# A change to a kernel

A Trainium2 kernel in Tile for eight cores. Each change is traced through the code before it is run; then its result is given, and at the end why.

## The inputs

From the reference program:

~~~python
kernel_name = 'mk_conv_preact_d2_conv_nchw128_r2_985831'
~~~

The reference program's inputs, by name, type and shape, before any split over the cores:

~~~text
x: bfloat16 [16, 64, 64, 64]
L0_conv_w_in: bfloat16 [128, 64]
L0_conv_b_in: bfloat16 [128]
L0_conv_kg_w1: bfloat16 [128, 128]
L0_conv_kg_b1: bfloat16 [128]
L0_conv_kg_w2: bfloat16 [1152, 128]
L0_conv_kg_b2: bfloat16 [1152]
L0_conv_w_out: bfloat16 [64, 128]
L0_conv_b_out: bfloat16 [64]
L1_conv_w_off: bfloat16 [18, 64, 3, 3]
L1_conv_b_off: bfloat16 [18]
L1_conv_w_mask: bfloat16 [9, 64, 3, 3]
L1_conv_b_mask: bfloat16 [9]
L1_conv_w_def: bfloat16 [64, 64, 3, 3]
L1_conv_w_1x1: bfloat16 [64, 91, 1, 1]
L1_conv_b_1x1: bfloat16 [64]
L1_conv_bn_gamma: bfloat16 [64]
L1_conv_bn_beta: bfloat16 [64]
L1_conv_bn_mean: bfloat16 [64]
L1_conv_bn_var: bfloat16 [64]
~~~

## The kernel

This version passes the check below.

~~~python
import contextlib
import numpy as np
import ml_dtypes
import concourse.bass as bass
import concourse.tile as tile
from concourse import mybir
BF = mybir.dt.bfloat16
F32 = mybir.dt.float32
U16 = mybir.dt.uint16
ACT = mybir.ActivationFunctionType
OP = mybir.AluOpType
RNG = 5
MAGIC = 12582912.0
PX = 4096
RING = 6
def input_shard_spec():
    return {"x": (("core_a", "core_b", "hbm"), None, None, None)}
def _first_group(a, ti):
    return (2 * a + ti - 1 - RNG) // 6
def _groups(a, ti):
    lo, hi = 2 * a + ti - 1 - RNG, 2 * a + ti + RNG
    g0 = _first_group(a, ti)
    return [(n, g0 + n) for n in range(3) if 0 <= g0 + n <= 10 and 6 * (g0 + n) <= hi and 6 * (g0 + n) + 5 >= lo]
def _last_group(qd):
    qd = min(qd, 7)
    return max(g for i in range(4) for ti in range(3) for _, g in _groups(4 * qd + i, ti))
def _consts():
    p = np.arange(128)
    bf = ml_dtypes.bfloat16
    ident = np.eye(128)
    sa = np.zeros((32, 128))
    sb = np.zeros((32, 128))
    for lane in range(128):
        b, r, q = lane // 64, lane // 32 % 2, lane % 32
        base = 12 * b + 6 * r
        for hl in range(2):
            sa[base + hl, lane] = 2.0 * (1 + q)
            sb[base + hl, lane] = 2.0 * (1 - q)
            w = 2 if q else 4
            sa[base + w + hl, lane] = -2.0
            sb[base + w + hl, lane] = 2.0
    sa = np.tile(sa, (4, 1))
    sb = np.tile(sb, (4, 1))
    wpk = np.zeros((128, 32))
    for i in range(128):
        wpk[i, (127 - i) // 4] = 16.0 ** ((127 - i) % 4)
    perm = np.zeros((128, 27))
    for t in range(9):
        perm[2 * t, t] = 0.5
        perm[2 * t + 1, 9 + t] = 1.0
        perm[18 + t, 18 + t] = 1.0
    cor = np.zeros((128, 256))
    for t in range(9):
        oob = np.zeros((64, 64))
        for y in range(64):
            for x in range(64):
                oob[y, x] = not (0 <= y + t // 3 - 1 < 64 and 0 <= x + t % 3 - 1 < 64)
        c = np.zeros(256)
        cc = oob[:, [0, 63]].copy()
        cc[0] = 0
        cc[63] = 0
        c[0:128] = -cc.reshape(-1)
        c[128:192] = -oob[0]
        c[192:256] = -oob[63]
        cor[t] = cor[64 + t] = c
    cb = np.concatenate([ident, sa, sb, wpk, perm, cor], axis=1).astype(bf)
    pair = np.where((p[:, None] // 2) == (p[None, :] // 2), 0.5, 0.0)
    a = np.arange(32)
    k = np.arange(9)
    yb = (2 * a[None, :, None] + (p[:, None, None] >= 64) + (k // 3)[None, None, :] - 1) * 0.5 - 0.5
    xb = (p[:, None] % 64) + (k % 3)[None, :] - 1.0
    pg = np.zeros((128, 1))
    for c in range(108):
        pg[c] = 8 * 4369.0 * (c // 6 % 2)
    cf = np.concatenate([pair, yb.reshape(128, -1), xb, pg], axis=1).astype(np.float32)
    cn = np.zeros((3, 32, 9))
    for n in range(3):
        for aa in range(32):
            for kk in range(9):
                cn[n, aa, kk] = 3 * (_first_group(aa, kk // 3) + n) - 1
    cn = np.broadcast_to(cn.reshape(1, -1), (128, 864)).astype(bf)
    return cb, cf, np.ascontiguousarray(cn)
def kernel(tc, ins, outs):
    _body(tc, ins, outs, False)
def _body(tc, ins, outs, solo):
    nc = tc.nc
    pe, dve, act, pool, sp = nc.tensor, nc.vector, nc.scalar, nc.gpsimd, nc.sync
    cb_np, cf_np, cn_np = _consts()
    cb_d = nc.inline_tensor(cb_np, name="c_bf")
    cf_d = nc.inline_tensor(cf_np, name="c_f32")
    cn_d = nc.inline_tensor(cn_np, name="c_cn")
    far_d = nc.dram_tensor("far_tags_scratch", [8, 2, 108, 128], U16)
    tags_d = nc.dram_tensor("tags_scratch", [8, 2, 108, 128], U16)
    pid = None if solo else {e.engine: e.partition_id() for e in (pool, sp)}
    of = outs[0][:, :, :, :].rearrange("b c h w -> (b c) (h w)")
    gat = None if solo else [nc.dram_tensor(f"gathered{q}", [128, 8, 512], BF) for q in range(8)]
    es = contextlib.ExitStack()
    with tc.manual_schedule(engines={mybir.EngineType.PE, mybir.EngineType.Activation, mybir.EngineType.DVE}), es:
        cst = es.enter_context(tc.sbuf_pool(name="cst", bufs=1))
        X1 = cst.tile([128, PX], F32, name="X1")
        G1S = cst.tile([128, 66, 64], BF, name="G1S")
        CB = cst.tile([128, cb_np.shape[1]], BF, name="CB")
        CF = cst.tile([128, cf_np.shape[1]], F32, name="CF")
        CN = cst.tile([128, 3, 288], BF, name="CN")
        ident = CB[:, 0:128]
        SA = CB[:, 128:256]
        SB = CB[:, 256:384]
        WPK = CB[:, 384:416]
        PERM = CB[0:27, 416:443]
        COR = CB[:, 443:699]
        PAIR = CF[:, 0:128]
        YB = CF[:, 128:416].rearrange("p (a k) -> p a k", a=32)
        XB = CF[:, 416:425]
        PG = CF[0:108, 425:426]
        ONE = cst.tile([128, 1], F32, name="ONE")
        NRNG = cst.tile([128, 1], F32, name="NRNG")
        warm_act = cst.tile([128, 1], F32, name="warm_act")
        WD = cst.tile([128, 2, 576], BF, name="WD")
        WOM = cst.tile([128, 64], BF, name="WOM")
        W27 = cst.tile([128, 9, 54], BF, name="W27")
        B54 = cst.tile([128, 54], F32, name="B54")
        EB = cst.tile([128, 32, 2, 64], BF, name="EB")
        OFF = cst.tile([128, 32, 2, 27], F32, name="OFF")
        M = cst.tile([128, 32, 9, 2], F32, name="M")
        TG = [[cst.tile([128, 27, 4, 32], U16, name=f"TG{b}_{s}") for s in range(2)] for b in range(2)]
        RTs = [cst.tile([128, 8, 3, 128], BF, name=f"RT{s}") for s in range(2)]
        ZB = [cst.tile([128, 2, 4, 576], BF, name=f"Z{s}") for s in range(RING)]
        G02 = [ZB[RING - 2 + e][:].rearrange("p b s f -> p (b s f)")[:, 0:4224].rearrange("p (h w) -> p h w", w=64) for e in range(2)]
        with tc.sbuf_pool(name="s1", bufs=1) as s1:
            ps1_cm = tc.psum_pool(name="ps1", bufs=2)
            ps1 = ps1_cm.__enter__()
            def stp(shape, dt, nm):
                return ps1.tile(shape, dt, name=nm, tag="setup")
            X = s1.tile([128, PX], BF, name="X")
            xf = ins["x"][:, :, :, :].rearrange("b c h w -> (b c) (h w)")
            for i in range(4):
                (sp if i % 2 == 0 else act).dma_start(out=X[:, i * 1024:(i + 1) * 1024], in_=xf[:, i * 1024:(i + 1) * 1024])
            sp.dma_start(out=CB[:], in_=cb_d[:, :])
            WI = s1.tile([128, 2, 64], BF, name="WI")
            act.dma_start(out=WI[:, 0, :], in_=ins["L0_conv_w_in"][:, :])
            act.dma_start(out=WI[:, 1, :], in_=ins["L0_conv_w_in"][:, :])
            KW1 = s1.tile([128, 128], BF, name="KW1")
            sp.dma_start(out=KW1[:], in_=ins["L0_conv_kg_w1"][:, :])
            KW2 = s1.tile([128, 9, 128], BF, name="KW2")
            act.dma_start(out=KW2[:], in_=ins["L0_conv_kg_w2"][:, :].rearrange("(c t) h -> c t h", t=9))
            sp.dma_start(out=CF[:], in_=cf_d[:, :])
            cols_b = s1.tile([128, 4], BF, name="cols_b")
            cols = s1.tile([128, 4], F32, name="cols")
            sp.dma_start(out=cols_b[:, 0:1], in_=ins["L0_conv_b_in"][:].unsqueeze(1))
            act.dma_start(out=cols_b[:, 1:2], in_=ins["L0_conv_kg_b1"][:].unsqueeze(1))
            for b in range(2):
                pool.dma_start(out=cols_b[64 * b:64 * b + 64, 2:3], in_=ins["L0_conv_b_out"][:].unsqueeze(1))
            B2 = s1.tile([1, 1152], BF, name="B2")
            sp.dma_start(out=B2[:], in_=ins["L0_conv_kg_b2"][:].unsqueeze(0))
            binr = s1.tile([128, 128], BF, name="binr")
            act.dma_start(out=binr[:], in_=ins["L0_conv_b_in"][:].partition_broadcast(128))
            WOT0 = s1.tile([64, 128], BF, name="WOT0")
            pool.dma_start(out=WOT0[:], in_=ins["L0_conv_w_out"][:, :])
            W27r = s1.tile([27, 576], BF, name="W27r")
            pool.dma_start(out=W27r[0:18, :], in_=ins["L1_conv_w_off"][:, :, :, :].rearrange("k c i j -> k (c i j)"))
            pool.dma_start(out=W27r[18:27, :], in_=ins["L1_conv_w_mask"][:, :, :, :].rearrange("k c i j -> k (c i j)"))
            b27c = s1.tile([27, 1], BF, name="b27c")
            pool.dma_start(out=b27c[0:18, :], in_=ins["L1_conv_b_off"][:].unsqueeze(1))
            pool.dma_start(out=b27c[18:27, :], in_=ins["L1_conv_b_mask"][:].unsqueeze(1))
            W1 = s1.tile([64, 91], BF, name="W1")
            pool.dma_start(out=W1[:], in_=ins["L1_conv_w_1x1"][:, :, :, :].rearrange("o i a b -> o (i a b)"))
            WDF = s1.tile([64, 576], BF, name="WDF")
            pool.dma_start(out=WDF[:], in_=ins["L1_conv_w_def"][:, :, :, :].rearrange("o c i j -> o (c i j)"))
            bnb = s1.tile([64, 5], BF, name="bnb")
            for i, nm in enumerate(["gamma", "beta", "mean", "var"]):
                pool.dma_start(out=bnb[:, i:i + 1], in_=ins["L1_conv_bn_" + nm][:].unsqueeze(1))
            pool.dma_start(out=bnb[:, 4:5], in_=ins["L1_conv_b_1x1"][:].unsqueeze(1))
            pool.dma_start(out=CN[:], in_=cn_d[:, :].rearrange("p (n a) -> p n a", n=3))
            ones = s1.tile([1, 128], BF, name="ones")
            ones9 = s1.tile([128, 1], BF, name="ones9")
            nhalf = s1.tile([128, 1], F32, name="nhalf")
            XP = s1.tile([128, 66, 66], BF, name="XP")
            W1s = s1.tile([64, 192], BF, name="W1s")
            mxn = s1.tile([128, 2], F32, name="mxn")
            dve.memset(nhalf[:], -0.5)
            dve.memset(ONE[:], 1.0)
            dve.memset(NRNG[:], -RNG / 2)
            dve.memset(ones[:], 1.0)
            dve.memset(ones9[:], 1.0)
            dve.memset(mxn[:], 0.0)
            for e in (0, 65):
                dve.memset(XP[:, e, :], 0.0)
                dve.memset(XP[:, :, e:e + 1], 0.0)
                dve.memset(G1S[:, e, :], 0.0)
                for g in G02:
                    dve.memset(g[:, e, :], 0.0)
            dve.memset(G02[0][:, :, 0:1], 0.0)
            dve.memset(G02[1][:, :, 63:64], 0.0)
            pool.memset(W27[:], 0.0)
            pool.memset(W1s[:], 0.0)
            for b in range(2):
                pool.memset(WD[64 * (1 - b):64 * (1 - b) + 64, b, :], 0.0)
            def warm(n):
                wt = ps1.tile([128, 256], F32, name="warm", tag="wo")
                for _ in range(n):
                    pe.matmul(wt[:], lhsT=ident, rhs=CB[:, 0:256], start=True, stop=True)
            def gn_stats(st, nm):
                mv = s1.tile([128, 2], F32, name=nm + "mv")
                dve.bn_aggr(mv[:], st[:].rearrange("p a b -> p (a b)"))
                dve.scalar_tensor_tensor(mv[:, 1:2], mv[:, 0:1], mv[:, 0:1], mv[:, 1:2], op0=OP.mult, op1=OP.add)
                pp = stp([128, 2], F32, nm + "pp")
                pe.matmul(pp[:], lhsT=PAIR, rhs=mv[:], start=True, stop=True)
                warm(25 if nm == "g1" else 20)
                gm = s1.tile([128, 4], F32, name=nm + "gm")
                dve.tensor_copy(gm[:, 0:2], pp[:])
                dve.scalar_tensor_tensor(gm[:, 2:3], gm[:, 0:1], gm[:, 0:1], gm[:, 1:2], op0=OP.mult, op1=OP.subtract)
                dve.tensor_scalar(gm[:, 2:3], gm[:, 2:3], -1.0, 0.0, op0=OP.mult, op1=OP.max)
                dve.tensor_scalar(gm[:, 2:3], gm[:, 2:3], 1e-5, None, op0=OP.add)
                pool.tensor_tensor(gm[:, 2:3], gm[:, 2:3], nhalf[:], op=OP.pow)
                dve.scalar_tensor_tensor(gm[:, 3:4], gm[:, 0:1], -1.0, gm[:, 2:3], op0=OP.mult, op1=OP.mult)
                return mv, gm
            st1 = s1.tile([128, 8, 6], F32, name="st1")
            for i in range(8):
                dve.bn_stats(st1[:, i, :], X[:, 512 * i:512 * i + 512])
            warm(7)
            w_inT = s1.tile([128, 128], F32, name="w_inT")
            t0 = stp([128, 128], BF, "t0")
            pe.transpose(t0[:], WI[:].rearrange("p a b -> p (a b)"), ident)
            act.copy(w_inT[:], t0[:])
            w1T = s1.tile([128, 128], F32, name="w1T")
            t1 = stp([128, 128], BF, "t1")
            pe.transpose(t1[:], KW1[:], ident)
            act.copy(w1T[:], t1[:])
            w2T = s1.tile([128, 9, 128], BF, name="w2T")
            for h in range(2):
                n = 5 - h
                t3 = stp([128, n, 128], BF, "t3")
                for i in range(n):
                    pe.transpose(t3[:, i, :], KW2[:, 5 * h + i, :], ident)
                act.copy(w2T[:, 5 * h:5 * h + n, :], t3[:])
            warm(4)
            w_outT = s1.tile([128, 64], BF, name="w_outT")
            t2 = stp([128, 64], BF, "t2")
            pe.transpose(t2[:], WOT0[:], ident[0:64, 0:64])
            act.copy(w_outT[:], t2[:])
            pool.tensor_copy(cols[:, 0:3], cols_b[:, 0:3])
            bo2 = cols[:, 2:3]
            mv1, gm1 = gn_stats(st1, "g1")
            for b in range(2):
                h = slice(64 * b, 64 * b + 64)
                dve.tensor_scalar(mxn[h, b:b + 1], mv1[h, 0:1], gm1[h, 2:3], gm1[h, 3:4], op0=OP.mult, op1=OP.add)
            for i in range(4):
                dst = XP[:, 1 + 16 * i:17 + 16 * i, 1:65]
                src = X[:, 1024 * i:1024 * i + 1024].rearrange("p (h w) -> p h w", w=64)
                act.activation(dst, src, ACT.Identity, scale=gm1[:, 2:3], bias=gm1[:, 3:4])
            pl = stp([128, 2], F32, "pl")
            pe.matmul(pl[:], lhsT=w_inT[:], rhs=mxn[:], start=True, stop=True)
            pooled = s1.tile([128, 2], F32, name="pooled")
            dve.tensor_scalar(pooled[:], pl[:], cols[:, 0:1], None, op0=OP.add)
            warm(5)
            hp = stp([128, 2], F32, "hp")
            pe.matmul(hp[:], lhsT=w1T[:], rhs=pooled[:], start=True, stop=True)
            hc = s1.tile([128, 2], F32, name="hc")
            dve.tensor_scalar(hc[:], hp[:], cols[:, 1:2], 0.0, op0=OP.add, op1=OP.max)
            warm(6)
            HB = s1.tile([128, 2, 2, 64], BF, name="HB")
            hcb = hc[:].unsqueeze(2).to_broadcast([128, 2, 64])
            dve.tensor_copy(HB[:, 0], hcb)
            dve.tensor_tensor(HB[:, 1], hcb, HB[:, 0], op=OP.subtract)
            Mt = s1.tile([128, 9, 128], BF, name="Mt")
            KBr = s1.tile([128, 9, 128], BF, name="KBr")
            KB = s1.tile([128, 128], BF, name="KB")
            b2v = B2[:].rearrange("p (c t) -> p t c", t=9)
            kps = []
            for i in range(3):
                kp = ps1.tile([128, 3, 128], F32, name="kp", tag=f"y{i % 2}")
                for hl in range(2):
                    pe.matmul(kp[:], lhsT=HB[:, hl].rearrange("p b c -> p (b c)"), rhs=w2T[:, 3 * i:3 * i + 3, :], start=hl == 0, stop=False)
                pe.matmul(kp[:], lhsT=ones[:], rhs=b2v[:, 3 * i:3 * i + 3, :], start=False, stop=True)
                dve.tensor_tensor(Mt[:, 3 * i:3 * i + 3, :], kp[:], w_inT[:].unsqueeze(1).to_broadcast([128, 3, 128]), op=OP.mult)
                kps.append(kp)
            for i in range(3):
                dve.tensor_tensor(KBr[:, 3 * i:3 * i + 3, :], kps[i][:], binr[:].unsqueeze(1).to_broadcast([128, 3, 128]), op=OP.mult)
            for b in range(2):
                sp.dma_start(out=KB[64 * b:64 * b + 9, :], in_=KBr[64 * b:64 * b + 1, :, :])
            mb = s1.tile([128, 2], F32, name="mb")
            st2 = s1.tile([128, 8, 6], F32, name="st2")
            ysl = {}
            def conv(ch):
                ys = [ps1.tile([128, 8, 64], F32, name=f"y{b}", tag=f"y{b}") for b in range(2)]
                for t in range(9):
                    ti, tj = divmod(t, 3)
                    for b in range(2):
                        pe.matmul(ys[b][:], lhsT=Mt[64 * b:64 * b + 64, t, :],
                                  rhs=XP[64 * b:64 * b + 64, 8 * ch + ti:8 * ch + ti + 8, tj:tj + 64], start=t == 0, stop=False)
                if ch == 0:
                    for b in range(2):
                        mp = stp([128, 1], F32, "mp")
                        pe.matmul(mp[:], lhsT=KB[64 * b:64 * b + 9, :], rhs=ones9[64 * b:64 * b + 9, :], start=True, stop=True)
                        dve.tensor_copy(mb[:, b:b + 1], mp[:])
                for b in range(2):
                    kb, rows = KB[64 * b:64 * b + 9, :], slice(64 * b, 64 * b + 9)
                    for e in range(2):
                        if ch == 7 * e:
                            pe.matmul(ys[b][:, 7 * e, :], lhsT=kb, rhs=COR[rows, 128 + 64 * e:192 + 64 * e], start=False, stop=False)
                    pe.matmul(ys[b][:, :, 0:64:63], lhsT=kb, rhs=COR[rows, 16 * ch:16 * ch + 16], start=False, stop=True)
                hms = []
                for b in range(2):
                    hm = s1.tile([128, 512], BF, name="hm", bufs=4)
                    act.activation(hm[:], ys[b][:].rearrange("p a c -> p (a c)"), ACT.Mish, bias=mb[:, b:b + 1])
                    hms.append(hm)
                ysl[ch] = hms
            def proj(ch):
                op_ = ps1.tile([128, 512], F32, name="wo", tag="wo")
                for b in range(2):
                    pe.matmul(op_[64 * b:64 * b + 64, :], lhsT=w_outT[:], rhs=ysl[ch][b][:], start=True, stop=True)
                xs = X1[:, 512 * ch:512 * ch + 512]
                dve.scalar_tensor_tensor(xs, op_[:], bo2, X[:, 512 * ch:512 * ch + 512], op0=OP.add, op1=OP.add)
                dve.bn_stats(st2[:, ch, :], xs)
            bn = s1.tile([64, 8], F32, name="bn")
            W1aT = s1.tile([64, 64], BF, name="W1aT")
            bcol = s1.tile([64, 128], BF, name="bcol")
            ebs = s1.tile([128, 64], BF, name="ebs")
            wdv = WDF[:].rearrange("o (c t) -> o t c", t=9)
            def wprep0():
                pool.tensor_copy(bn[:, 0:5], bnb[:])
                pool.tensor_scalar(bn[:, 5:6], bn[:, 3:4], 1e-5, None, op0=OP.add)
                pool.tensor_tensor(bn[:, 5:6], bn[:, 5:6], nhalf[0:64, :], op=OP.pow)
                pool.tensor_tensor(bn[:, 5:6], bn[:, 5:6], bn[:, 0:1], op=OP.mult)
                pool.tensor_tensor(bn[:, 6:7], bn[:, 4:5], bn[:, 2:3], op=OP.subtract)
                pool.tensor_tensor(bn[:, 6:7], bn[:, 6:7], bn[:, 5:6], op=OP.mult)
                pool.tensor_tensor(bn[:, 6:7], bn[:, 6:7], bn[:, 1:2], op=OP.add)
                pool.tensor_tensor(bn[:, 7:8], bn[:, 5:6], bn[:, 5:6], op=OP.add)
                pool.tensor_copy(bcol[:], bn[:, 6:7].to_broadcast([64, 128]))
                bbc = s1.tile([27, 128], BF, name="bbc")
                pool.tensor_copy(bbc[:], b27c[:].to_broadcast([27, 128]))
                w27p = stp([128, 9, 27], F32, "w27p")
                w27v = W27r[:].rearrange("o (c t) -> o t c", t=9)
                for b in range(2):
                    for t in range(9):
                        pe.matmul(w27p[64 * b:64 * b + 64, t, :], lhsT=w27v[:, t, :], rhs=PERM, start=True, stop=True)
                b54p = stp([128, 27], F32, "b54p")
                pe.matmul(b54p[:], lhsT=bbc[:], rhs=PERM, start=True, stop=True)
                for b in range(2):
                    act.copy(W27[64 * b:64 * b + 64, :, 27 * b:27 * b + 27], w27p[64 * b:64 * b + 64])
                    act.copy(B54[:, 27 * b:27 * b + 27], b54p[:])
                act.activation(W1s[:, 0:64], W1[:, 0:64], ACT.Copy, scale=bn[:, 5:6])
                act.activation(W1s[:, 160:169], W1[:, 64:82:2], ACT.Copy, scale=bn[:, 7:8])
                act.activation(W1s[:, 169:178], W1[:, 65:82:2], ACT.Copy, scale=bn[:, 5:6])
                act.activation(W1s[:, 178:187], W1[:, 82:91], ACT.Copy, scale=bn[:, 5:6])
            def wprep1():
                t5 = stp([128, 2, 64], BF, "t5")
                pe.transpose(t5[0:64, 0, :], W1s[:, 0:64], ident[0:64, 0:64])
                pe.transpose(t5[:, 1, :], W1s[:, 64:192], ident[0:64, 0:64])
                act.copy(W1aT[:], t5[0:64, 0, :])
                act.copy(WOM[:], t5[:, 1, :])
                ebp = stp([128, 64], F32, "ebp")
                pe.matmul(ebp[:], lhsT=bcol[:], rhs=ident[0:64, 0:64], start=True, stop=True)
                act.copy(ebs[:], ebp[:])
                pool.tensor_copy(EB[:].rearrange("p a b o -> p (a b) o"), ebs[:].unsqueeze(1).to_broadcast([128, 64, 64]))
            def wprep2():
                for k0, k1 in ((0, 5), (5, 9)):
                    wp = stp([128, k1 - k0, 64], F32, "wp")
                    for k in range(k0, k1):
                        for b in range(2):
                            pe.matmul(wp[64 * b:64 * b + 64, k - k0, :], lhsT=wdv[:, k, :], rhs=W1aT[:], start=True, stop=True)
                    for b in range(2):
                        h = slice(64 * b, 64 * b + 64)
                        act.copy(WD[h, b, 64 * k0:64 * k1], wp[h].rearrange("p k o -> p (k o)"))
            def zeros():
                for s in range(RING - 2):
                    pool.memset(ZB[s][:, :, 0, :], 0.0)
                for s in range(2):
                    pool.memset(RTs[s][:], 0.0)
                    for b in range(2):
                        pool.memset(TG[b][s][64 * (1 - b):64 * (1 - b) + 64], 0)
            fillers = {1: [zeros], 2: [wprep0], 4: [wprep1], 5: [wprep2]}
            conv(0)
            for ch in range(8):
                if ch < 7:
                    conv(ch + 1)
                for u in fillers.get(ch, []):
                    u()
                proj(ch)
            warm(18)
            _, gm2 = gn_stats(st2, "g2")
            ps1_cm.__exit__(None, None, None)
            ps_o = es.enter_context(tc.psum_pool(name="ps_o", bufs=2, reuse_waits="tile"))
            ps_m = es.enter_context(tc.psum_pool(name="ps_m", bufs=4, reuse_waits="tile"))
            ps_b = es.enter_context(tc.psum_pool(name="ps_b", bufs=2, reuse_waits="tile"))
            cuts = [0, 17, 33, 49, 64]
            sc, bi = gm2[:, 2:3], gm2[:, 3:4]
            x1v = X1[:].rearrange("p (h w) -> p h w", w=64)
            def apply(i):
                src, r = x1v[:, cuts[i]:cuts[i + 1]], slice(1 + cuts[i], 1 + cuts[i + 1])
                act.activation(G1S[:, r, :], src, ACT.Identity, scale=sc, bias=bi)
                dve.tensor_scalar(G02[0][:, r, 1:64], src[:, :, 0:63], sc, bi, op0=OP.mult, op1=OP.add)
                (pool if i >= 1 else dve).tensor_scalar(G02[1][:, r, 0:63], src[:, :, 1:64], sc, bi, op0=OP.mult, op1=OP.add)
            shifted = [G02[0], G1S[:], G02[1]]
            opts = {}
            def off_mm(c):
                opts[c] = opt = (ps_b if c < 2 else ps_o).tile([128, 8, 54], F32, name="opt", tag="pb" if c < 2 else "O")
                for i in range(8):
                    a = 8 * c + i
                    for t in range(9):
                        ti, tj = divmod(t, 3)
                        pe.matmul(opt[:, i, :], lhsT=shifted[tj][:, 2 * a + ti:2 * a + ti + 2, :],
                                  rhs=W27[:, t, :], start=t == 0, stop=t == 8)
            def off_evac(c):
                oc = OFF[:, 8 * c:8 * c + 8]
                dve.tensor_tensor(oc.rearrange("p a b k -> p a (b k)"), opts[c][:], B54[:].unsqueeze(1).to_broadcast([128, 8, 54]), op=OP.add)
            def off_mask(c):
                oc = OFF[:, 8 * c:8 * c + 8]
                act.activation(M[:, 8 * c:8 * c + 8], oc[:, :, :, 18:27].rearrange("p a b k -> p a k b"), ACT.Sigmoid)
            evac_n = [0]
            early = [True]
            def evac(out, in_):
                evac_n[0] += 1
                if not early[0] and evac_n[0] % (3 if evac_n[0] > 80 else 6) == 0:
                    dve.tensor_copy(out, in_)
                else:
                    act.copy(out, in_)
            def zgen_units(g, slot=None):
                zb = ZB[g % RING if slot is None else slot]
                def unit(sl, h, b):
                    def run():
                        j = 3 * g + sl
                        zp = ps_m.tile([128, 288], F32, name="zp", tag="m")
                        pe.matmul(zp[:], lhsT=G1S[:, 1 + 2 * j:3 + 2 * j, :],
                                  rhs=WD[:, b, 288 * h:288 * h + 288], start=True, stop=True)
                        evac(zb[:, b][:, 1 + sl, 288 * h:288 * h + 288], zp[:])
                    return run
                def zero(sl):
                    def run():
                        for b in range(2):
                            pool.memset(zb[:, b][:, 1 + sl, :], 0.0)
                    return run
                us = []
                for sl in range(3):
                    if 3 * g + sl >= 32:
                        us.append(zero(sl))
                    else:
                        us += [unit(sl, h, b) for h in range(2) for b in range(2)]
                return us
            zs, later = [], []
            for g in range(_last_group(0) + 1):
                for at, u in enumerate(zgen_units(g)):
                    (zs if at % 4 < 2 else later).append(u)
            def zpop(k):
                for u in zs[:k]:
                    u()
                del zs[:k]
            for c in range(4):
                apply(c)
        s2 = es.enter_context(tc.sbuf_pool(name="s2", bufs=1, reuse_waits="tile"))
        chunks = [(0, 1), (1, 1), (2, 2), (4, 2), (6, 2)]
        chunk_of = {q: (i, q - q0) for i, (q0, nq) in enumerate(chunks) for q in range(q0, q0 + nq)}
        def prep_units(c, far=None):
            q0, nq = chunks[c] if far is None else (c, 1)
            a0, na = 4 * q0, 4 * nq
            F = 18 * na
            oc = OFF[:, a0:a0 + na]
            mc = M[:, a0:a0 + na].rearrange("p a k b -> p (a k b)")
            RT = RTs[c % 2 if far is None else 1][:, 0:na]
            first = c < 2 or far is not None
            groups = CN[:, :, 9 * a0:9 * a0 + 9 * na] if far is None else far[:]
            td = tags_d if far is None else far_d
            def t_(name, shape, dt=F32):
                return s2.tile([128] + shape, dt, name=name, tag=f"{name}{nq}" if far is None else f"far_{name}", bufs=2 if first and far is None else 1)
            V = {}
            def akb(t):
                return t.rearrange("p (a k b) -> p a k b", a=na, k=9)
            def u_y():
                z, f = t_("z", [F]), t_("f", [F])
                j = t_("j", [2, F], BF)
                dve.tensor_tensor(akb(z[:]), oc[:, :, :, 0:9].rearrange("p a b k -> p a k b"),
                                  YB[:, a0:a0 + na].unsqueeze(3).to_broadcast([128, na, 9, 2]), op=OP.add)
                dve.tensor_scalar(f[:], z[:], MAGIC, MAGIC, op0=OP.add, op1=OP.subtract)
                dve.tensor_tensor(z[:], z[:], f[:], op=OP.subtract)
                dve.scalar_tensor_tensor(j[:, 0], z[:], 0.0, f[:], op0=OP.is_ge, op1=OP.add)
                dve.tensor_copy(j[:, 1], f[:])
                V.update(z=z, j=j)
            def u_w():
                z, VW = V["z"], t_("VW", [F, 2, 3])
                dve.scalar_tensor_tensor(z[:], z[:], -1.0, z[:], op0=OP.mult, op1=OP.max)
                dve.tensor_tensor(VW[:, :, 0, 0], z[:], mc, op=OP.mult)
                dve.scalar_tensor_tensor(VW[:, :, 1, 0], mc, 0.5, VW[:, :, 0, 0], op0=OP.mult, op1=OP.subtract)
                V.update(VW=VW)
            def u_x():
                xc, H4, fx = t_("xc", [F]), t_("H4", [F, 2], BF), t_("fx", [F, 2])
                dve.tensor_tensor(akb(xc[:]), oc[:, :, :, 9:18].rearrange("p a b k -> p a k b"),
                                  XB.unsqueeze(1).unsqueeze(3).to_broadcast([128, na, 9, 2]), op=OP.add)
                for v in range(2):
                    dve.tensor_scalar(H4[:, :, v], xc[:], 32.0 - v, 4.0, op0=OP.is_ge, op1=OP.mult)
                V.update(fx=fx, H4=H4, xc=xc)
            def u_vw():
                VW, fx = V["VW"], V["fx"]
                dve.scalar_tensor_tensor(fx[:], V["H4"][:], -8.0, V["xc"][:].unsqueeze(2).to_broadcast([128, F, 2]), op0=OP.mult, op1=OP.add)
                dve.tensor_tensor(VW[:, :, :, 1:3], VW[:, :, :, 0:1].to_broadcast([128, F, 2, 2]),
                                  fx[:].unsqueeze(2).to_broadcast([128, F, 2, 2]), op=OP.mult)
            def rt(hl):
                return RT.rearrange("p a j (g q) -> p (a j) g q", g=4)[:, :, 0:3, hl:24:2]
            def vwv():
                return V["VW"][:].rearrange("p (a j g b) r i -> p (a j) g (b r i)", a=na, j=3, g=3, b=2)
            def u_hi():
                act.copy(rt(0), vwv())
            def u_om():
                act.copy(RT[:, :, 0:2, 96:114], oc[:, :, :, 0:18])
                act.copy(RT[:, :, 0:2, 114:123], M[:, a0:a0 + na].rearrange("p a k b -> p a b k"))
            def u_lo():
                (dve if first else pool).tensor_tensor(rt(1), vwv(), rt(0), op=OP.subtract)
            def u_t1():
                t1 = t_("t1", [2, 3, 9 * na, 2], BF)
                for r in range(2):
                    (dve if first else pool).tensor_tensor(
                        t1[:, r], V["j"][:, r].rearrange("p (ak b) -> p ak b", b=2).unsqueeze(1).to_broadcast([128, 3, 9 * na, 2]),
                        groups.unsqueeze(3).to_broadcast([128, 3, 9 * na, 2]), op=OP.subtract)
                V.update(t1=t1)
            def u_t2():
                t1, t2 = V["t1"], t_("t2", [2, 3, 9 * na, 2], BF)
                f1 = t1[:].rearrange("p r n c b -> p (r n c b)")
                dve.tensor_scalar(f1, f1, 0.0, None, op0=OP.max)
                dve.scalar_tensor_tensor(t2[:].rearrange("p r n c b -> p (r n c b)"), f1, 3.0, f1, op0=OP.is_le, op1=OP.mult)
                V.update(t2=t2, T=t_("T", [2, 9 * na, 2, 2, 3], BF))
            def u_T(r, v):
                def run():
                    eng = pool if (r, v) in (((0, 0),) if first else ((0, 0), (0, 1), (1, 0))) else dve
                    eng.tensor_tensor(V["T"][:, :, :, r, v, :].rearrange("p b c n -> p c b n"),
                                      V["t2"][:, r].rearrange("p n c b -> p c b n"),
                                      V["H4"][:, :, v].rearrange("p (c b) -> p c b", b=2).unsqueeze(3).to_broadcast([128, 9 * na, 2, 3]), op=OP.add)
                return run
            def u_tag():
                tp = ps_m.tile([108, 2, na, 32], F32, name="tp", tag="m")
                T = V["T"][:].rearrange("p b (a k) r v n -> p b a (k r v n)", k=9)
                for b in range(2):
                    for i in range(na):
                        pe.matmul(tp[:, b, i, :], lhsT=T[:, b, i], rhs=WPK, start=True, stop=True)
                tgs = s2.tile([108, 2, nq, 128], U16, name="tgs", tag=f"tgs{nq}" if far is None else "far_tgs", bufs=2 if far is None else 1)
                act.activation(tgs[:].rearrange("p b q e -> p (b q e)"), tp[:].rearrange("p b a e -> p (b a e)"), ACT.Identity, bias=PG)
                for b in range(2):
                    sp.dma_start(out=td[q0:q0 + nq, b].rearrange("q p e -> p q e"), in_=tgs[:, b])
            Ts = [u_T(r, v) for r in range(2) for v in range(2)]
            return [u_y, u_x, u_t1, u_t2] + Ts + [u_w, u_vw, u_hi, u_om, u_lo, u_tag]
        Rt = {}
        def tag_loads(qd, far=False):
            slot, td = (1, far_d) if far else (qd % 2, tags_d)
            for x0, x1, v in ((1, 32, 0), (0, 1, 1)):
                for b in range(2):
                    tg = TG[b][slot]
                    for r in range(2):
                        src = td[qd, b].rearrange("(k r v n) e -> r v k (n e)", k=9, r=2, v=2)
                        lo = 64 * b + 32 * r
                        sp.dma_start(out=tg[lo + x0:lo + x1].rearrange("p (k n) t e -> p k (n t e)", k=9),
                                     in_=src[r, v].partition_broadcast(x1 - x0))
        def r_units(qd, far=False):
            rt_, at = (RTs[1], 0) if far else (RTs[chunk_of[qd][0] % 2], 4 * chunk_of[qd][1])
            def unit(j):
                def run():
                    if j == 0:
                        Rt[qd] = s2.tile([128, 3, 512], BF, name="R", tag="far_R" if far else "R", bufs=1 if far else 2)
                    rp = ps_m.tile([128, 4, 128], BF, name="rp", tag="m")
                    for i in range(4):
                        pe.transpose(rp[:, i, :], rt_[:, at + i, j, :], ident)
                    evac(Rt[qd][:, j, :], rp[:].rearrange("p a b -> p (a b)"))
                return run
            return [unit(j) for j in range(3)]
        Ot, Ss, pas, pbs = {}, {}, {}, {}
        def init_o(qd):
            Ot[qd] = O = ps_o.tile([128, 4, 2, 64], F32, name="O", tag="O")
            pe.matmul(O[:], lhsT=ident, rhs=EB[:, 4 * qd:4 * qd + 4], start=True, stop=False)
            for b in range(2):
                for i in range(4):
                    pe.matmul(O[:, i, b, :], lhsT=Rt[qd][96:128, b, 128 * i:128 * i + 128], rhs=WOM[96:128, :], start=False, stop=False)
        steps = [(qd, k) for qd in range(8) for k in range(9)]
        def do_pa(s):
            qd, k = steps[s]
            j, g = divmod(k, 3)
            pas[s] = ps_m.tile([128, 512], F32, name="pa", tag="m")
            pe.matmul(pas[s][:], lhsT=SA[32 * g:32 * g + 32, :], rhs=Rt[qd][32 * g:32 * g + 32, j, :], start=True, stop=True)
        def do_pb(s):
            qd, k = steps[s]
            j, g = divmod(k, 3)
            pbs[s] = ps_b.tile([128, 512], F32, name="pb", tag="pb")
            pe.matmul(pbs[s][:], lhsT=SB[32 * g:32 * g + 32, :], rhs=Rt[qd][32 * g:32 * g + 32, j, :], start=True, stop=True)
        def pair_ab(s):
            for i in range(s, s + 2):
                do_pa(i)
            for i in range(s, s + 2):
                do_pb(i)
            for i in range(s, s + 2):
                do_s(i)
        def do_s(s, far=False):
            sa_ = s2.tile([128, 512], BF, name="sa_", tag="sa_", bufs=2)
            S = s2.tile([128, 512], BF, name="S", tag="far_S" if far else "S", bufs=1 if far else 6)
            act.activation(sa_[:], pas.pop(s)[:], ACT.Relu)
            dve.scalar_tensor_tensor(S[:], pbs.pop(s)[:], 0.0, sa_[:], op0=OP.max, op1=OP.min)
            Ss[s] = S
        def sparse(s, i0, i1):
            qd, k = steps[s]
            S, O = Ss[s], Ot[qd]
            for i in range(i0, i1):
                gl = _groups(4 * qd + i, k // 3)
                for b in range(2):
                    for gi, (n, gg) in enumerate(gl):
                        last = k == 8 and i == 3 and b == 1 and gi == len(gl) - 1
                        pe.matmul_sparse(O[:, i, b, :], lhsT=S[:, 128 * i:128 * i + 128], tags=TG[b][qd % 2][:, 3 * k + n, i, :],
                                         rhs=ZB[gg % RING][:, b][:, :, 64 * k:64 * k + 64], start=False, stop=last)
        def far_flag():
            big = s2.tile([128, 32, 2, 9], BF, name="big")
            hit = s2.tile([128, 2], F32, name="hit")
            dy = OFF[:, :, :, 0:9]
            for e, sign in enumerate((1.0, -1.0)):
                act.activation(big[:], dy, ACT.Relu, scale=sign, bias=NRNG[:], accum_out=hit[:, e:e + 1])
            return hit
        def far_count(hit):
            cnt = ps_m.tile([1, 1], F32, name="cnt", tag="m")
            for e in range(2):
                pe.matmul(cnt[:], lhsT=hit[:, e:e + 1], rhs=ONE[:], start=e == 0, stop=e == 1)
            flag = s2.tile([1, 1], F32, name="flag")
            act.copy(flag[:], cnt[:])
            return flag[:].bitcast(mybir.dt.int32)
        def far_pass(kept):
            far = s2.tile([128, 3, 36], BF, name="far")
            for sl in range(3):
                pool.memset(ZB[3 + sl][:, :, 0, :], 0.0)
            for m in range(4):
                for n in range(3):
                    dve.memset(far[:, n, :], float(3 * (3 * m + n) - 1))
                    if 3 * m + n <= 10:
                        for u in zgen_units(3 * m + n, 3 + n):
                            u()
                for qd in range(8):
                    us = prep_units(qd, far)
                    for u in us:
                        u()
                    tag_loads(qd, True)
                    for u in r_units(qd, True):
                        u()
                    O = ps_o.tile([128, 4, 2, 64], F32, name="O", tag="O")
                    eb = EB[:, 4 * qd:4 * qd + 4]
                    todo = [(k, i, b, n) for k in range(9) for i in range(4) for b in range(2) for n in range(3)
                            if 3 * m + n <= 10 and 3 * m + n not in [g for _, g in _groups(4 * qd + i, k // 3)]]
                    pe.matmul(O[:], lhsT=ident, rhs=eb, start=True, stop=not todo)
                    for k in range(9):
                        if any(t[0] == k for t in todo):
                            do_pa(9 * qd + k)
                            do_pb(9 * qd + k)
                            do_s(9 * qd + k, True)
                        for t in todo:
                            if t[0] == k:
                                _, i, b, n = t
                                pe.matmul_sparse(O[:, i, b, :], lhsT=Ss[9 * qd + k][:, 128 * i:128 * i + 128], tags=TG[b][1][:, 3 * k + n, i, :],
                                                 rhs=ZB[3 + n][:, b][:, :, 64 * k:64 * k + 64], start=False, stop=t == todo[-1])
                    act.copy(eb, O[:])
            for now, before in zip((Rt, Ss), kept):
                now.clear()
                now.update(before)
        SOt = {}
        def send(cc, qd, oq):
            if solo:
                sp.dma_start(out=of[0:128, 512 * qd:512 * qd + 512], in_=oq[:])
            else:
                cc.remote_dma_broadcast_einops(gat[qd][:, :, :], oq[:], remote_sem=cc.sems[qd], repeat="R p f -> S p R f")
        def fetch(cc, qds, eng):
            if not solo:
                for q in qds:
                    cc.wait_inc(cc.sems[q], 16, acquire=[gat[q][:, :, :]])
                for arm in tc.Switch({eng.engine: pid[eng.engine]}, 8):
                    if arm == 0:
                        for q in qds:
                            eng.dma_start(out=of[:, 512 * q:512 * q + 512].rearrange("(r p) f -> p r f", p=128), in_=gat[q][:, :, :])
        def finish_units(cc, qd):
            def u1():
                SO = s2.tile([128, 4, 128], BF, name="SO", tag="SO", bufs=2)
                act.activation(SO[:].rearrange("p a b -> p (a b)"), Ot.pop(qd)[:].rearrange("p a b o -> p (a b o)"), ACT.Silu)
                SOt[qd] = SO
            def u2():
                fp = ps_m.tile([128, 4, 128], BF, name="fp", tag="m")
                for i in range(4):
                    pe.transpose(fp[:, i, :], SOt[qd][:, i, :], ident)
                sl = slice(512 * qd, 512 * qd + 512)
                oq = s2.tile([128, 512], BF, name="oq", tag="oq", bufs=4)
                dve.tensor_tensor(oq[:], fp[:].rearrange("p a b -> p (a b)"), X1[:, sl], op=OP.add)
                send(cc, qd, oq)
            return [u1, u2]
        def main(cc):
            main_(cc)
        def main_(cc):
            zdone = _last_group(0) + 1
            p0, p1 = prep_units(0), prep_units(1)
            def run(us):
                for u in us:
                    u()
            act.activation(warm_act[:], ONE[:], ACT.Sigmoid)
            off_mm(0)
            off_evac(0)
            off_mm(1)
            run(p0[:8])
            off_evac(1)
            zpop(4)
            off_mask(0)
            off_mm(2)
            zpop(5)
            p0[-1]()
            tag_loads(0)
            off_mask(1)
            off_mm(3)
            run(p0[8:12])
            off_evac(2)
            off_evac(3)
            hit = far_flag()
            run(p0[12:-1])
            zpop(3)
            run(r_units(0))
            flag = far_count(hit)
            off_mask(2)
            off_mask(3)
            act.activation(warm_act[:], ONE[:], ACT.Silu)
            pair_ab(0)
            run(p1[:8])
            with tc.If(nc.values_load(flag) == 0, preferred_fallthrough_block=False) as near:
                pass
            with near.Else():
                far_pass((dict(Rt), dict(Ss)))
            early[0] = False
            init_o(0)
            zpop(100)
            n = len(steps)
            zq = later
            pend = {s: [] for s in range(n + 1)}
            side = {s: [] for s in range(n + 1)}
            def sp_put(table, qd, slots, units):
                for at, u in zip(slots, units):
                    table[9 * qd + at].append(u)
            sp_put(side, 0, (0, 0, 0, 1, 1), p1[8:-1])
            sp_put(pend, 0, (0,), p1[-1:])
            for c, q, slots in ((2, 0, (1, 2, 3, 5, 6, 6, 6, 6, 4, 7, 8, 9, 9, 10)),
                                (3, 1, (2, 3, 4, 5, 6, 6, 6, 6, 10, 11, 12, 13, 14, 10)),
                                (4, 3, (2, 3, 4, 5, 6, 6, 6, 6, 10, 11, 12, 13, 14, 10))):
                us = prep_units(c)
                sp_put(side, q, slots[:-1], us[:-1])
                sp_put(pend, q, slots[-1:], us[-1:])
            for qd in range(8):
                if qd < 7:
                    sp_put(pend, qd, (2, 3, 4), r_units(qd + 1))
                    sp_put(side, qd, (2,), [lambda q=qd + 1: tag_loads(q)])
                if qd > 0:
                    f1, f2 = finish_units(cc, qd - 1)
                    sp_put(side, qd, (0,), [f1])
                    sp_put(pend, qd, (int(qd < 7),), [f2])
                if qd == 4:
                    sp_put(side, qd, (6,), [lambda: fetch(cc, (0, 1, 2), pool)])
            zlast = 10
            for s in range(n):
                qd, k = steps[s]
                if k == 0:
                    while zdone <= zlast and zdone - RING < (8 * qd - 6) // 6 and zdone <= _last_group(qd + 1 + min(qd, 1)):
                        zq += zgen_units(zdone)
                        zdone += 1
                if s == 1:
                    for r in range(RING - 2, RING):
                        pool.memset(ZB[r][:, :, 0, :], 0.0)
                for _ in range(1 + (qd == 0)):
                    if zq:
                        zq.pop(0)()
                if s < 2:
                    pair_ab(2 * s + 2)
                elif s % 2 == 0 and s + 2 < n:
                    for i in range(s + 2, s + 4):
                        if steps[i][1] == 0:
                            init_o(steps[i][0])
                    if s + 4 < n:
                        pair_ab(s + 4)
                for u in side[s]:
                    u()
                sparse(s, 0, 2)
                for _ in range(1 + (qd == 0)):
                    if zq:
                        zq.pop(0)()
                for u in pend[s]:
                    u()
                sparse(s, 2, 4)
            for u in finish_units(cc, 7):
                u()
            fetch(cc, (3, 4, 5, 6, 7), sp)
        if solo:
            main(None)
        else:
            with tc.collective(replica_groups=[list(range(8))], shared_outs=[g[:, :, :] for g in gat], sems=8) as cc:
                main(cc)
~~~

## The check

Each version is built for the chip and then run in the instruction-level simulator with its race detector on. The run must end, and the outputs must be finite and agree with the reference within bounds. A version can fail by a data race, a semaphore race, a deadlock, NaN or inf, wrong values, a read of memory that it has not written, or a refusal by the build. The simulator fills memory that was never written with NaN and refuses most reads of bytes that still belong to an earlier tile. Tile gives a tile its slot at its first write; tiles of one tag take their slots in the order in which the code first writes them, while other ready work may be reordered; a deadlock over slots is found when the kernel is built.

## Change 1, to the kernel above

~~~diff
--- before.py
+++ after.py
@@ -93,7 +93,10 @@
     tags_d = nc.dram_tensor("tags_scratch", [8, 2, 108, 128], U16)
     pid = None if solo else {e.engine: e.partition_id() for e in (pool, sp)}
     of = outs[0][:, :, :, :].rearrange("b c h w -> (b c) (h w)")
-    gat = None if solo else [nc.dram_tensor(f"gathered{q}", [128, 8, 512], BF) for q in range(8)]
+    gat = None if solo else [nc.dram_tensor(f"gathered{q}", [128, 8, 512], BF) for q in range(7)]
+    pieces = [(512 * q, 512) for q in range(7)] + [(512 * 7, 256), (512 * 7 + 256, 256)]
+    if not solo:
+        gat += [nc.dram_tensor(f"gathered7{h}", [128, 8, 256], BF) for h in range(2)]
     es = contextlib.ExitStack()
     with tc.manual_schedule(engines={mybir.EngineType.PE, mybir.EngineType.Activation, mybir.EngineType.DVE}), es:
         cst = es.enter_context(tc.sbuf_pool(name="cst", bufs=1))
@@ -651,11 +654,12 @@
                 now.clear()
                 now.update(before)
         SOt = {}
-        def send(cc, qd, oq):
+        def send(cc, p, oq):
+            c0, n = pieces[p]
             if solo:
-                sp.dma_start(out=of[0:128, 512 * qd:512 * qd + 512], in_=oq[:])
+                sp.dma_start(out=of[0:128, c0:c0 + n], in_=oq)
             else:
-                cc.remote_dma_broadcast_einops(gat[qd][:, :, :], oq[:], remote_sem=cc.sems[qd], repeat="R p f -> S p R f")
+                cc.remote_dma_broadcast_einops(gat[p][:, :, :], oq, remote_sem=cc.sems[p], repeat="R p f -> S p R f")
         def fetch(cc, qds, eng):
             if not solo:
                 for q in qds:
@@ -663,20 +667,25 @@
                 for arm in tc.Switch({eng.engine: pid[eng.engine]}, 8):
                     if arm == 0:
                         for q in qds:
-                            eng.dma_start(out=of[:, 512 * q:512 * q + 512].rearrange("(r p) f -> p r f", p=128), in_=gat[q][:, :, :])
+                            c0, w = pieces[q]
+                            eng.dma_start(out=of[:, c0:c0 + w].rearrange("(r p) f -> p r f", p=128), in_=gat[q][:, :, :])
         def finish_units(cc, qd):
+            halves = [slice(0, 4)] if qd < 7 else [slice(0, 2), slice(2, 4)]
             def u1():
                 SO = s2.tile([128, 4, 128], BF, name="SO", tag="SO", bufs=2)
-                act.activation(SO[:].rearrange("p a b -> p (a b)"), Ot.pop(qd)[:].rearrange("p a b o -> p (a b o)"), ACT.Silu)
+                O = Ot.pop(qd)
+                for h in halves:
+                    act.activation(SO[:, h].rearrange("p a b -> p (a b)"), O[:, h].rearrange("p a b o -> p (a b o)"), ACT.Silu)
                 SOt[qd] = SO
             def u2():
-                fp = ps_m.tile([128, 4, 128], BF, name="fp", tag="m")
-                for i in range(4):
-                    pe.transpose(fp[:, i, :], SOt[qd][:, i, :], ident)
-                sl = slice(512 * qd, 512 * qd + 512)
                 oq = s2.tile([128, 512], BF, name="oq", tag="oq", bufs=4)
-                dve.tensor_tensor(oq[:], fp[:].rearrange("p a b -> p (a b)"), X1[:, sl], op=OP.add)
-                send(cc, qd, oq)
+                for n, h in enumerate(halves):
+                    fp = ps_m.tile([128, 4, 128], BF, name="fp", tag="m")
+                    for i in range(h.start, h.stop):
+                        pe.transpose(fp[:, i, :], SOt[qd][:, i, :], ident)
+                    cs = slice(128 * h.start, 128 * h.stop)
+                    dve.tensor_tensor(oq[:, cs], fp[:, h].rearrange("p a b -> p (a b)"), X1[:, 512 * qd + cs.start:512 * qd + cs.stop], op=OP.add)
+                    send(cc, qd + n, oq[:, cs])
             return [u1, u2]
         def main(cc):
             main_(cc)
@@ -711,15 +720,20 @@
             off_mask(2)
             off_mask(3)
             act.activation(warm_act[:], ONE[:], ACT.Silu)
+            run(p1[:8])
             pair_ab(0)
-            run(p1[:8])
             with tc.If(nc.values_load(flag) == 0, preferred_fallthrough_block=False) as near:
                 pass
             with near.Else():
                 far_pass((dict(Rt), dict(Ss)))
-            early[0] = False
+            wt = ps_o.tile([128, 256], F32, name="warm", tag="O")
+            def warm2(k):
+                for _ in range(k):
+                    pe.matmul(wt[:], lhsT=ident, rhs=CB[:, 0:256], start=True, stop=True)
             init_o(0)
             zpop(100)
+            warm2(12)
+            early[0] = False
             n = len(steps)
             zq = later
             pend = {s: [] for s in range(n + 1)}
@@ -768,6 +782,8 @@
                         pair_ab(s + 4)
                 for u in side[s]:
                     u()
+                if s < 6:
+                    warm2(2)
                 sparse(s, 0, 2)
                 for _ in range(1 + (qd == 0)):
                     if zq:
@@ -777,9 +793,9 @@
                 sparse(s, 2, 4)
             for u in finish_units(cc, 7):
                 u()
-            fetch(cc, (3, 4, 5, 6, 7), sp)
+            fetch(cc, (3, 4, 5, 6, 7, 8), sp)
         if solo:
             main(None)
         else:
-            with tc.collective(replica_groups=[list(range(8))], shared_outs=[g[:, :, :] for g in gat], sems=8) as cc:
+            with tc.collective(replica_groups=[list(range(8))], shared_outs=[g[:, :, :] for g in gat], sems=9) as cc:
                 main(cc)
~~~

### Trace

1. The hunks in order.
 - `gat` becomes seven buffers [128, 8, 512] plus `gathered70` and `gathered71` of [128, 8, 256]. `pieces` gives the column start and width of nine pieces.
 - `send` takes a piece index and an AP, and uses `gat[p]` and `cc.sems[p]`.
 - `fetch` takes its columns from `pieces[q]`.
 - `finish_units` gets `halves`: one slice for qd < 7, two for qd 7. It touches O (PSUM tag O), SO, fp (PSUM tag m) and oq.
 - `run(p1[:8])` moves ahead of `pair_ab(0)`.
 - A new PSUM tile `wt` of [128, 256] fp32 uses tag O of `ps_o`. `warm2(12)` follows `zpop(100)`, and `early[0] = False` moves after both.
 - `warm2(2)` runs in steps 0 to 5.
 - The last fetch covers pieces 3 to 8, and `sems` becomes 9.

2. Pieces. Entries 0..6 are (512q, 512), entry 7 is (3584, 256) and entry 8 is (3840, 256). They end at 4096 = PX with no gap or overlap. `gat +=` runs only when `not solo`, so the None of the solo form is not extended. gat[7] and gat[8] are the two half buffers, and `shared_outs` iterates over all nine.

3. Sends. For qd 0, `halves` is [slice(0, 4)], so n = 0, cs = 0:512, and `send(cc, 0, oq[:, 0:512])` is the old call. qd 3 uses sems[3] in the same way. For qd 7, n = 0 sends oq[:, 0:256] to gat[7] with sems[7], and n = 1 sends oq[:, 256:512] to gat[8] with sems[8]. Source [128, 256] matches destination [128, 8, 256] under `"R p f -> S p R f"`. Each row piece is 512 bytes, contiguous in its partition.

4. Is a semaphore shared between two pieces? Indices 0..8 are each used by one send and one `cc.wait_inc(cc.sems[q], 16, ...)`. Sharing one semaphore between two DMAs in flight is the hazard the Trainium skill describes in the DMA page, and the change avoids it by giving the second half its own. The count 16 per piece does not depend on width in any printed line; how the collective forms that count is left out. Nine semaphores against the 256 on the core, of which some are reserved, is small.

5. Fetches. At qd 4, slot 6 (s = 42), pieces 0, 1 and 2 are fetched on the pool queue. They were sent by f2 of qd 0..2, at s = 10, 19 and 28. The final fetch takes 3..8, all sent by then. For q = 8, `of[:, 3840:4096]` rearranged to (p, 8, 256) equals the shape of gat[8]. All nine pieces are fetched once.

6. Silu halves. For qd 7, O[:, 0:2] is [128, 2, 2, 64], flattened to 256, and SO[:, 0:2] is [128, 2, 128], flattened to 256. The other half is the same. SO is therefore fully written before `SOt[qd] = SO` is used.

7. Could the first Silu read the bank of O(7) while the sparse matmuls for i = 2, 3 still write other columns of it? The two touch disjoint bytes, and the Trainium skill's PSUM page says disjoint columns of one bank still collide. Dependencies between engines are, however, tracked per PSUM bank within a tensor, and the u1 of qd 7 is written after `sparse(71, 2, 4)`. The Silu therefore waits for the last matmul on that bank.

8. The fp halves. For n = 0, fp is a new tile, transposes write i = 0, 1, and the add reads `fp[:, 0:2]`. For n = 1, another fp gets i = 2, 3 and the add reads `fp[:, 2:4]`. No unwritten half is read. Each fp has its own slot of the four in tag m, hence its own bank, so PE writing the second does not meet DVE reading the first. The add has one PSUM input and one SBUF input (X1), and writes bf16 to SBUF. X1 columns are 3584:3840 and 3840:4096. DVE writes oq[:, 256:512] while the first send may read oq[:, 0:256]: disjoint bytes, and the tile is held until both sends are done.

9. Moved `run(p1[:8])`. Its units are u_y, u_x, u_t1, u_t2 and four u_T. They read OFF rows 4..7, written by `off_evac(0)`, plus YB, XB and CN. They need no result of `pair_ab(0)`. Their tiles have bufs = 2 because c = 1 is `first`, so chunk 0 keeps the other slot. DVE now does them before the two do_s of steps 0 and 1. Those wait on PE and ACT, which do not wait on p1. `kept` still captures Ss[0] and Ss[1], since pair_ab(0) precedes the If.

10. Moved `early`. It decides only whether evac uses ACT or DVE. The remaining zs units now all go to `act.copy`. Consumers of ZB follow through tracked dependencies.

11. Slots of tag O, bufs 2. First writes in code order are opt(2), opt(3), the far tiles inside Else, O(0) in `init_o(0)`, wt in `warm2(12)`, then O(1). Both opts were read by `off_evac(2)` and `off_evac(3)` before the If, so O(0) and wt get the two slots. The last warm2 is at s = 5.

12. When does O(1) need a slot? `init_o` runs for i in (s+2, s+3) with s even and k == 0. Step 9 is reached at s = 6 (i = 8, 9). At s = 6 wt has no later accessor, while O(0) lives until its Silu in side[9]. One slot is free just in time. Had warm2 run at s = 6, after init_o(1), PE would block on itself; `if s < 6:` excludes that.

13. Would O(1) be tied to O(0)'s slot by strict rotation? Then PE would wait at s = 6 for a Silu that needs PE's steps 6..8, a deadlock. Slot allocation is from a free pool, so the freed wt slot serves. O(2) is asked for at s = 16 and O(0) was freed at s = 9, so the later ones alternate as before.

14. warm2 against accumulation in O. wt is padded to its own bank, and `start=True` clears only that bank's bits, so O(0)'s bits and partial sums stay. The warm matmul takes bf16 operands ident and CB[:, 0:256], 256 fp32 columns, legal for one bank. Nobody reads wt, so no engine meets PE there; successive writes are PE alone, in program order.

15. Weighing. The shape, index and semaphore changes agree everywhere, and neither half of fp is read unwritten. The riskiest access is wt in the two-slot tag O, closed by `if s < 6:` ahead of init_o(1) at s = 6. The remaining doubt is slot choice and the collective's unseen handling of nine buffers. The forecast is a pass.

Verdict before the run: it passes the check (chance of passing: 77 in 100).

### Result

The version passed the check.

## Why change 1 passed

A near version deadlocked:

~~~text
concourse.bass_interp.DeadlockException: Deadlock detected!
Tile O_11556 (needed by I-11557, InstMatmult from kernel.py::568) is waiting for a slot of tag 'O' (without tag= or offset=, a tile's tag is its name) of pool 'ps_o' (bufs=2); all of that tag's slots are held by O_11189, warm_11188.
If the tiles on a line above must be live at the same time, raise bufs= for their tag or give some of them another tag.
Core 0, ins I-11558, InstMatmult from kernel.py::571 deadlocked waiting for instruction I-11557, InstMatmult from kernel.py::568 to start in instruction I-11558
[cut]
~~~

From that version to this one:

~~~diff
--- before.py
+++ after.py
@@ -783,5 +783,5 @@
                 for u in side[s]:
                     u()
-                if s < 7:
+                if s < 6:
                     warm2(2)
                 sparse(s, 0, 2)
~~~

Tag `O` of `ps_o` has `bufs=2`, and from `init_o(0)` and `warm2(12)` on, both slots are held by O(0) and `wt`. O(1) needs a slot when `init_o(1)` is written, at s = 6, because `for i in range(s + 2, s + 4)` then covers 8 and 9 and step 9 has k = 0. O(0) is released only by the Silu in `side[9]`. So `wt` must have its last matmul before that point.

`if s < 6:` puts that matmul at s = 5, and the freed slot goes to O(1). With `if s < 7:`, one more `warm2(2)` is written at s = 6, after `init_o(1)` in the same iteration. PE keeps the written order, so O(1)'s first matmul waits for a slot whose holder is released only by a later PE matmul. The message says this: O_11556 waits, while O_11189 and warm_11188 hold all slots. They are O(1), O(0) and `wt`: in this pool only `wt` has the name `warm`, O_11189 is the `O` tile numbered next after it, and lines 568 and 571 are the two matmuls of `init_o`.

The deciding rule, that a tile holds its slot until its last access and two slots cannot serve three live tiles, comes from the message and the code.

On a chip. No chip run of this version is shown, and a pass in the simulator leaves that open.

The trace in hindsight. Step 12 decided it and named the very failure of the near version: `if s < 6:` keeps the last warm matmul ahead of `init_o(1)`. Step 9 is false in one detail: "DVE now does them". Seven of the eight units of `p1[:8]` run on DVE; for chunk 1, `u_T(0, 0)` goes to `pool`, by `((0, 0),) if first`. Its conclusion is unaffected, since that unit too needs nothing from `pair_ab(0)`. The other numbers recount: sends at s = 10, 19 and 28, a fetch at s = 42, O(2) at s = 16. Step 13's strict-rotation doubt is settled: the run ended, so O(1) took the slot `wt` left. Step 4's count for the half-width pieces rested on left-out lines, and the pass settles it for the simulator.

To carry over. When a long-lived scratch tile is added to a two-slot PSUM tag, find the iteration in which the tag's next tile is first written, and check that the scratch tile's last access is written before it on the same in-order engine.
